# A change to a kernel

A Trainium2 kernel in Tile for eight cores. Each change is traced through the code before it is run; then its result is given, and at the end why.

## The inputs

From the reference program:

~~~python
kernel_name = 'mk_seq_postln_d1_jaxref_r8_4fed11'
~~~

The reference program's inputs, by name, type and shape, before any split over the cores:

~~~text
L0_attn_x: bfloat16 [4, 512, 256]
L0_attn_W_in: bfloat16 [256, 512]
L0_attn_conv_w: bfloat16 [256, 256, 4]
L0_attn_conv_b: bfloat16 [256]
L0_attn_W_x: bfloat16 [256, 160]
L0_attn_W_dt: bfloat16 [128, 256]
L0_attn_b_dt: bfloat16 [256]
L0_attn_A_log: bfloat16 [256, 16]
L0_attn_D: bfloat16 [256]
L0_attn_W_out: bfloat16 [256, 256]
L0_ffn_w_router: bfloat16 [256]
L0_ffn_wq: bfloat16 [256, 2048]
L0_ffn_bq: bfloat16 [2048]
L0_ffn_wk: bfloat16 [256, 1024]
L0_ffn_bk: bfloat16 [1024]
L0_ffn_wv: bfloat16 [256, 1024]
L0_ffn_bv: bfloat16 [1024]
L0_ffn_wo: bfloat16 [2048, 256]
L0_ffn_w_gate: bfloat16 [256, 1024]
L0_ffn_w_up: bfloat16 [256, 1024]
L0_ffn_w_down: bfloat16 [1024, 256]
L0_ffn_ln1_w: bfloat16 [256]
L0_ffn_ln2_w: bfloat16 [256]
~~~

## The kernel

This version passes the check below.

~~~python
import math
import numpy as np
import concourse.bass as bass
from concourse import mybir
from concourse.libnrt import PhysicalAddress, get_dma_mask_from_physical, logical_to_physical_core_id
F32, F16, BF, U32 = mybir.dt.float32, mybir.dt.float16, mybir.dt.bfloat16, mybir.dt.uint32
A = mybir.AluOpType
AF = mybir.ActivationFunctionType
X = mybir.AxisListType.X
EIGHT = ("core_a", "core_b", "hbm")
def input_shard_spec():
    return {
        "L0_attn_x": (("core_a", "core_b"), None, None),
        "L0_attn_W_dt": (None, "hbm"),
        "L0_attn_b_dt": ("hbm",),
        "L0_attn_A_log": ("hbm", None),
        "L0_attn_D": ("hbm",),
        "L0_ffn_wq": (None, EIGHT),
        "L0_ffn_bq": (EIGHT,),
        "L0_ffn_wk": (None, EIGHT),
        "L0_ffn_bk": (EIGHT,),
        "L0_ffn_wv": (None, EIGHT),
        "L0_ffn_bv": (EIGHT,),
    }
C_I, C_Z, C_IOTA, C_IOTB, C_TCOL, C_BAT, C_I2 = 0, 128, 376, 440, 504, 508, 516
C_END = 580
CH = [(0, 128), (128, 256), (384, 128)]
def _const16():
    p = np.arange(128)
    c = np.zeros((128, C_END), np.float32)
    c[:, C_I:C_I + 128] = np.eye(128)
    c[p, C_Z + 120 + p // 16] = 1.0
    c[:, C_IOTA:C_IOTA + 64] = np.arange(64)[None, :]
    c[:, C_IOTB:C_IOTB + 64] = 511 - 2 * np.arange(64)[None, :]
    c[:, C_TCOL:C_TCOL + 4] = p[:, None] + 128 * np.arange(4)[None, :]
    c[:, C_I2:C_I2 + 64] = (p[:, None] % 64 == np.arange(64)[None, :])
    c[:, C_BAT:C_BAT + 8] = 512 * (np.arange(8) // 2)[None, :]
    return c.astype(np.float16)
def _trig():
    inv = 1.0 / 10000.0 ** (np.arange(0, 128, 2, dtype=np.float32) / np.float32(128))
    ang = np.arange(512, dtype=np.float32)[:, None] * inv.astype(np.float32)
    return np.concatenate([np.cos(ang), np.cos(ang), np.sin(ang), np.sin(ang)], -1).astype(np.float16)
def kernel(tc, ins, outs):
    nc = tc.nc
    ve, sc, pe, gp, sp = nc.vector, nc.scalar, nc.tensor, nc.gpsimd, nc.sync
    out = outs[0][:, :, :].flatten_outer_dims()
    W = {k: ins[k][tuple(slice(None) for _ in ins[k].shape)] for k in ins}
    cst_d = nc.inline_tensor(_const16(), name="cst16")
    eye_d = nc.inline_tensor(np.eye(128, dtype=np.float32), name="eye32")
    trig_d = nc.inline_tensor(_trig(), name="trig16")
    ENG = mybir.EngineType
    with (
        tc.sbuf_pool(name="w", bufs=1) as wp,
        tc.sbuf_pool(name="t", bufs=2) as tp,
        tc.psum_pool(name="ps", bufs=1) as pp,
    ):
        def psum(tag, bufs):
            return pp.tile([128, 512], F32, tag=tag, bufs=bufs, name=f"ps_{tag}")
        def psA():
            return psum("A", 2)
        def psB():
            return psum("B", 4)
        def psO():
            return psum("O", 1)
        def T(shape, dt, name):
            return wp.tile(list(shape), dt, name=name)
        yall0 = T([128, 8, CH[0][1]], F16, "yall0")
        yp = {c: T([128, CH[c][1]], F16, f"yp{c}") for c in (1, 2)}
        ball = [T([128, 8, 128 if n_ == 128 else 256], BF, f"ball{c}") for c, (_, n_) in enumerate(CH)]
        xg = T([128, 8, 130], F16, "xg")
        aall = T([128, 8, 64], BF, "aall")
        fall = T([128, 2, 256], BF, "fall")
        xn = T([128, 4, 256], BF, "xn")
        cw = T([128, 2, 1024], BF, "cw")
        cst = T([128, C_END], F16, "cst")
        win = T([128, 2, 512], BF, "win")
        wx = T([128, 2, 160], BF, "wx")
        wdt = T([128, 128], BF, "wdt")
        wout = T([128, 2, 256], BF, "wout")
        rowsL = T([32, 128], BF, "rowsL")
        alog = T([128, 2, 16], BF, "alog")
        cbr = T([128, 256], BF, "cbr")
        bvr = T([128, 128], BF, "bvr")
        dbc = T([128, 128], BF, "dbc")
        I32 = T([128, 128], F32, "I32")
        wrb = T([128, 256], BF, "wrb")
        zz = T([128, 256], F16, "zz")
        ve.memset(zz[:], 0.0)
        bdr2 = T([128, 2, 2, 64], BF, "bdr2")
        ve.memset(cbr[:], 0.0)
        ve.memset(bdr2[:], 0.0)
        ve.memset(bvr[:], 0.0)
        onesr = T([128, 256], F16, "onesr")
        ve.memset(onesr[:], 1.0)
        ve.memset(rowsL[:], 0.0)
        cwv = W["L0_attn_conv_w"].rearrange("(h o) i k -> h o (i k)", h=2)
        xv = W["L0_attn_x"][0].rearrange("(i p) c -> p i c", p=128)
        winv = W["L0_attn_W_in"].rearrange("(h p) c -> p h c", p=128)
        sp.dma_start(out=cst[:, 0:C_I + 128], in_=cst_d[:, 0:C_I + 128])
        sc.dma_start(out=xn[:, 0, :], in_=xv[:, 0, :])
        sc.dma_start(out=cw[:, 0, :], in_=cwv[0])
        sp.dma_start(out=win[:, :, 0:256], in_=winv[:, :, 0:256])
        sp.dma_start(out=cw[:, 1, :], in_=cwv[1])
        sc.preload_act_table_set("natural_log_exp_and_others")
        for j in range(2):
            gp.dma_start(out=alog[64 * j:64 * j + 64], in_=W["L0_attn_A_log"].rearrange("(s p) n -> p s n", p=64))
        gp.dma_start(out=cbr[0:1, :], in_=W["L0_attn_conv_b"][None, :])
        gp.dma_start(out=bdr2[0:1], in_=W["L0_attn_b_dt"].rearrange("(z c) -> z c", z=2)[None, :, None, :].to_broadcast([1, 2, 2, 64]))
        sp.dma_start(out=xn[:, 1:3, :], in_=xv[:, 1:3, :])
        sp.dma_start(out=cst[:, C_I + 128:], in_=cst_d[:, C_I + 128:])
        sp.dma_start(out=wx[:], in_=W["L0_attn_W_x"].rearrange("(h p) c -> p h c", p=128))
        sp.dma_start(out=wdt[:], in_=W["L0_attn_W_dt"][:, :])
        sp.dma_start(out=dbc[:], in_=W["L0_attn_D"][None, :].to_broadcast([128, 128]))
        sp.dma_start(out=xn[:, 3, :], in_=xv[:, 3, :])
        sp.dma_start(out=win[:, :, 256:512], in_=winv[:, :, 256:512])
        sp.dma_start(out=wout[:], in_=W["L0_attn_W_out"].rearrange("(h p) c -> p h c", p=128))
        sp.dma_start(out=I32[:], in_=eye_d[:])
        sp.dma_start(out=wrb[:], in_=W["L0_ffn_w_router"][None, :].to_broadcast([128, 256]))
        row_src = [("L0_ffn_bq", 2), ("L0_ffn_bk", 1), ("L0_ffn_ln1_w", 2), ("L0_ffn_ln2_w", 2), ("L0_ffn_w_router", 2)]
        r0 = {}
        n = 0
        for name, k in row_src:
            r0[name] = n
            sp.dma_start(out=rowsL[n:n + k, :], in_=W[name].rearrange("(k c) -> k c", c=128))
            n += k
        sp.dma_start(out=bvr[0:1, :], in_=W["L0_ffn_bv"][None, :])
        G = T([128, 4, 512], F16, "G")
        sp.dma_start(out=G[:, :, 256:512], in_=trig_d.rearrange("(i p) c -> p i c", p=128))
        wqk = T([128, 2, 3, 128], BF, "wqk")
        wv_ = T([128, 2, 128], BF, "wv_")
        wo = T([128, 16, 256], BF, "wo")
        wg = T([128, 2, 1024], BF, "wg")
        wu = T([128, 2, 1024], BF, "wu")
        wd = T([128, 8, 256], BF, "wd")
        sp.dma_start(out=wqk[:, :, 0:2, :], in_=W["L0_ffn_wq"].rearrange("(h p) (a c) -> p h a c", p=128, a=2))
        sp.dma_start(out=wqk[:, :, 2, :], in_=W["L0_ffn_wk"].rearrange("(h p) c -> p h c", p=128))
        sp.dma_start(out=wv_[:], in_=W["L0_ffn_wv"].rearrange("(h p) c -> p h c", p=128))
        sp.dma_start(out=wo[:], in_=W["L0_ffn_wo"].rearrange("(j p) c -> p j c", p=128))
        sp.dma_start(out=wg[:], in_=W["L0_ffn_w_gate"].rearrange("(h p) c -> p h c", p=128))
        sp.dma_start(out=wu[:], in_=W["L0_ffn_w_up"].rearrange("(h p) c -> p h c", p=128))
        sp.dma_start(out=wd[:], in_=W["L0_ffn_w_down"].rearrange("(j p) c -> p j c", p=128))
        I16 = cst[:, C_I:C_I + 128]
        pid_v = ve.partition_id()
        half_v = ve.snap(pid_v % 2)
        pid_p = pe.partition_id()
        half_p = pe.snap(pid_p % 2)
        oth_p = pe.snap(1 - pid_p % 2)
        bat_p = pe.snap((pid_p // 2) * 2)
        pid_g = gp.partition_id()
        half_g = gp.snap(pid_g % 2)
        def const(v, name):
            t = T([128, 1], F32, name)
            gp.memset(t[:], v)
            return t
        eps5 = const(1e-5, "eps5")
        eps6 = const(1e-6, "eps6")
        epsr = const(1e-11, "epsr")
        epsb = const(2.5e-11, "epsb")
        ones16 = T([128, 128], F16, "ones16")
        gp.memset(ones16[:], 1.0)
        for c in (1, 2):
            gp.memset(yp[c][:], 0.0)
        gp.memset(fall[:], 0.0)
        cT = T([128, 2, 4, 256], F16, "cT")
        cwr = cw[:].rearrange("p h (i k) -> p h i k", k=4)
        E16 = T([128, 2048], F16, "E16")
        EA = T([128, 2048], BF, "EA")
        a32 = T([128, 2, 16], F32, "a32")
        ah = T([128, 2, 16], BF, "ah")
        D2 = T([128, 2, 512], F16, "D2")
        wdt2 = T([128, 2, 2, 64], BF, "wdt2")
        xs = T([128, 2, 512], F16, "xs")
        wxB = T([128, 2, 2, 128], F16, "wxB")
        diagD = T([128, 128], F16, "diagD")
        xT = T([128, 2, 512], BF, "xT")
        xcp = T([128, 2, 516], F16, "xcp")
        gp.memset(xcp[:, :, 0:3], 0.0)
        u = T([128, 2, 512], F16, "u")
        BC = T([128, 2, 512], F16, "BC")
        du = T([128, 512], F16, "du")
        sr = T([128, 512], F16, "sr")
        dAr = {k: [T([128, k, 512 // k + 2], F32, f"dA{k}_{j}") for j in range(4)] for k in (2, 4)}
        bur = {k: [T([128, k, 512 // k + 2], F16, f"bu{k}_{j}") for j in range(4)] for k in (2, 4)}
        HH = [T([128, 16, n_ + 2], F16, f"HH{c}") for c, (_, n_) in enumerate(CH)]
        st = T([128, 4, 6], F32, "st")
        mv = T([128, 4, 2], F32, "mv")
        ow = T([128, 4], F32, "ow")
        lv = T([128, 3, 4], F32, "lv")
        dl = T([128, 2, 4], F32, "dl")
        sg = T([128, 4], F32, "sg")
        nbg = T([128, 4], F32, "nbg")
        rstd = T([128, 4], F32, "rstd")
        rc = T([128, 2, 4], F32, "rc")
        junk = T([128, 4, 256], F32, "junk")
        score = T([128, 4], F32, "score")
        wrf = T([128, 256], F32, "wrf")
        sw = T([128, 1], F32, "sw")
        PX = T([128, 4, 32], F16, "PX")
        vecs = T([128, 32], F32, "vecs")
        vrot = T([128, 32], F32, "vrot")
        wrot = T([128, 2, 3, 128], BF, "wrot")
        rrot = T([32, 128], BF, "rrot")
        wrc = T([128, 2], F16, "wrc")
        iot = T([128, 2, 32], F16, "iot")
        iot4 = T([128, 4, 32], F16, "iot4")
        cnt = T([128, 4, 2], F32, "cnt")
        scale = 1.0 / math.sqrt(128.0)
        scr = T([128, 4], F16, "scr")
        tcol = T([128, 4], F16, "tcol")
        def vec(name, k=0):
            j = r0[name] + k
            return vecs[:, j:j + 1]
        def v2(ap, n):
            return ap[:, 0:2 * n].rearrange("p (h t) -> p h t", h=2)
        def evict(eng, dst, src):
            if eng is sc:
                sc.activation(dst, src, AF.Copy)
            else:
                ve.tensor_copy(dst, src)
        def warm(k, n):
            ps = psB()
            for _ in range(k):
                pe.matmul(ps[:, 0:n], zz[:, 0:128], zz[:, 0:n], start=True, stop=True)
        def conv_weights(oh):
            for ih in range(2):
                ps = psB()
                for k in range(4):
                    pe.matmul(ps[:, k * 128:(k + 1) * 128], cwr[:, oh, ih * 128:(ih + 1) * 128, k], I16, start=True, stop=True)
                evict(sc if ih == 0 else ve, cT[:, ih, :, oh * 128:(oh + 1) * 128], ps[:].rearrange("p (k o) -> p k o", k=4))
        def f1(c, eng, bank=psA):
            t0, n = CH[c]
            ps = bank()
            for h in range(2):
                for i in range(n // 128):
                    pe.matmul(ps[:, h * n + i * 128:h * n + (i + 1) * 128], xn[:, t0 // 128 + i, h * 128:(h + 1) * 128], I16, start=True, stop=True)
            evict(eng, xT[:, :, t0:t0 + n], v2(ps, n))
        def f2(c, bank=psA):
            t0, n = CH[c]
            ps = bank()
            for o in range(2):
                for h in range(2):
                    pe.matmul(ps[:, o * n:(o + 1) * n], win[:, h, o * 128:(o + 1) * 128], xT[:, h, t0:t0 + n], start=(h == 0), stop=(h == 1))
            return lambda eng: evict(eng, xcp[:, :, 3 + t0:3 + t0 + n], v2(ps, n))
        def conv_mms(c, ps):
            t0, n = CH[c]
            for o in range(2):
                first = True
                for h in range(2):
                    for k in range(4):
                        pe.matmul(ps[:, o * n:(o + 1) * n], cT[:, h, k, o * 128:(o + 1) * 128], xcp[:, h, t0 + k:t0 + k + n], start=first, stop=False)
                        first = False
                        yield
                pe.matmul(ps[:, o * n:(o + 1) * n], cbr[:, o * 128:(o + 1) * 128], onesr[:, 0:n], start=False, stop=True)
                yield
        def run(gen, k=99):
            for _ in range(k):
                if next(gen, 1):
                    return
        def silu_a(ps, w, tag):
            e = tp.tile([128, w], F32, tag=tag, name=tag)
            sc.activation(e[:], ps[:, 0:w], AF.Exp, scale=-1.0)
            sc.activation(e[:], e[:], AF.Ln, bias=1.0)
            sc.activation(e[:], e[:], AF.Exp, scale=-1.0)
            return e
        def f3u(c, ps, e):
            t0, n = CH[c]
            ve.tensor_tensor(u[:, :, t0:t0 + n], v2(ps, n), v2(e, n), A.mult)
            return lambda: sc.activation(xs[:, :, t0:t0 + n], v2(ps, n), AF.Copy)
        def f4(c, eng):
            t0, n = CH[c]
            sl = slice(t0, t0 + n)
            ps = psA()
            pb = (psB if c == 0 else psA)()[:, 0:2 * n]
            for h in range(2):
                pe.matmul(ps[:, 0:n], wx[:, h, 0:128], u[:, h, sl], start=(h == 0), stop=(h == 1))
            dt = tp.tile([128, 256], F16, tag="dt", name="dt")
            evict(eng, dt[:, 0:n], ps[:, 0:n])
            def bc_mm():
                for z in range(2):
                    for h in range(2):
                        pe.matmul(pb[:, z * n:(z + 1) * n], wxB[:, h, z, :], u[:, h, sl], start=(h == 0), stop=(h == 1))
            def wdt_mm():
                for z in range(2):
                    o = ps[:, z * n:(z + 1) * n]
                    pe.matmul(o, wdt2[:, z].rearrange("p j c -> p (j c)"), dt[:, 0:n], start=True, stop=False)
                    pe.matmul(o, bdr2[:, z].rearrange("p j c -> p (j c)"), onesr[:, 0:n], start=False, stop=True)
            p = tp.tile([128, 512], F32, tag="p", name="p")
            def softplus():
                sp_exp()
                sp_ln()
            def sp_exp():
                sc.activation(p[:, 0:2 * n], ps[:, 0:2 * n], AF.Exp)
            def sp_ln():
                sc.activation(p[:, 0:2 * n], p[:, 0:2 * n], AF.Ln, bias=1.0)
            def bc():
                sc.activation(BC[:, :, sl], pb.rearrange("p (h t) -> p h t", h=2), AF.Copy)
            def fin():
                ve.scalar_tensor_tensor(D2[:, :, sl], v2(p, n), 20.0, v2(ps, n), A.min, A.max)
                for z in range(2):
                    q = slice(64 * z, 64 * z + 64)
                    ve.tensor_tensor(du[q, sl], D2[q, z, sl], u[q, bass.ds(half_v, 1), sl].rearrange("p a t -> p (a t)"), A.mult)
            return bc_mm, wdt_mm, (sp_exp, sp_ln) if c == 1 else softplus, bc, fin
        def gate(t0, n):
            sl = slice(t0, t0 + n)
            ps = psA()
            for h in range(2):
                pe.matmul(ps[:, 0:n], win[:, h, bass.ds(half_p * 128 + 256, 128)], xT[:, h, sl], start=(h == 0), stop=(h == 1))
            e = silu_a(ps, n, f"eg{n}")
            return lambda: ve.tensor_tensor(sr[:, sl], ps[:, 0:n], e[:], A.mult)
        ybank = psum("Y", 1)
        units = []
        for c, (_, n_) in enumerate(CH):
            units += [(c, g, 512 // n_) for g in range(0, 16, 512 // n_)]
        first = {c: min(i for i, w in enumerate(units) if w[0] == c) for c in range(3)}
        pdu = {}
        dub_ = {}
        hcs = {}
        def ring(i):
            c, g0, k = units[i]
            return dAr[k][i % 4], bur[k][i % 4]
        def bcast(i):
            c, g0, k = units[i]
            t0, n = CH[c]
            sl = slice(t0, t0 + n)
            pd, pu = psB(), psB()
            pdu[i] = (pd, pu)
            for j in range(k):
                g = g0 + j
                pe.matmul(pd[:, j * n:(j + 1) * n], EA[:, g * 128:(g + 1) * 128], D2[:, g // 8, sl], start=True, stop=True)
            for j in range(k):
                g = g0 + j
                pe.matmul(pu[:, j * n:(j + 1) * n], E16[:, g * 128:(g + 1) * 128], du[:, sl], start=True, stop=True)
        on_pool = (3, 7, 11)
        direct = (0, 1)
        def dub_act(i):
            pd, pu = pdu[i]
            if i in direct:
                dub_[i] = pu
            else:
                dub = tp.tile([128, 512], F16, tag="dub", bufs=4, name="dub")
                dub_[i] = dub
                sc.activation(dub[:], pu[:], AF.Copy)
        def da_act(i):
            c, g0, k = units[i]
            sc.activation(ring(i)[0][:, :, 2:], pdu[i][0][:].rearrange("p (j t) -> p j t", j=k), AF.Exp)
        def act(i):
            dub_act(i)
            da_act(i)
        def bu(i):
            c, g0, k = units[i]
            t0, n = CH[c]
            (gp if i in on_pool else ve).tensor_tensor(ring(i)[1][:, :, 2:], dub_[i][:].rearrange("p (j t) -> p j t", j=k),
                             BC[:, 0:1, t0:t0 + n].to_broadcast([128, k, n]), A.mult)
        def carry(i):
            c, g0, k = units[i]
            if c:
                gp.tensor_copy(ring(i)[1][:, :, 1], HH[c - 1][:, g0:g0 + k, CH[c - 1][1] + 1])
        def scan(i):
            c, g0, k = units[i]
            f = lambda ap: ap.rearrange("p j t -> p (j t)")
            dA, bu_ = ring(i)
            ve.tensor_tensor_scan(f(HH[c][:, g0:g0 + k, :]), f(dA[:]), f(bu_[:]), 0.0, A.mult, A.add)
        def hc(i, eng=None):
            c, g0, k = units[i]
            t0, n = CH[c]
            h = tp.tile([128, 512], F16, tag="hc", bufs=6, name="hc")
            hcs[i] = h
            (eng or gp).tensor_tensor(h[:].rearrange("p (j t) -> p j t", j=k), HH[c][:, g0:g0 + k, 2:],
                                      BC[:, 1:2, t0:t0 + n].to_broadcast([128, k, n]), A.mult)
        def nsum(i):
            c, g0, k = units[i]
            t0, n = CH[c]
            y = ybank[:, t0:t0 + n]
            if g0 == 0:
                pe.matmul(y, diagD[:], u[:, bass.ds(half_p, 1), t0:t0 + n].rearrange("p a t -> p (a t)"), start=True, stop=False)
            for j in range(k):
                g = g0 + j
                pe.matmul(y, cst[:, C_Z + 120 - 8 * g:C_Z + 248 - 8 * g], hcs[i][:, j * n:(j + 1) * n], start=False, stop=(g == 15))
        def fetch(i):
            bcast(i)
            act(i)
        def prep(i):
            bu(i)
            carry(i)
        def step(i, hc_eng=None, lag=4, ahead=2):
            if ahead and i + ahead < len(units):
                fetch(i + ahead)
                if i + ahead in on_pool:
                    prep(i + ahead)
            if i + 1 < len(units) and i + 1 not in on_pool:
                prep(i + 1)
            if i - lag >= 0:
                nsum(i - lag)
            scan(i)
            hc(i, hc_eng)
        def late_prep():
            ve.reduce_sum(sw[:], wrb[:], axis=X)
            gp.tensor_scalar(sw[:], sw[:], -1.0 / 256, None, A.mult)
            sc.activation(wrf[:], wrb[:], AF.Identity, bias=sw[:])
            gp.tensor_scalar(rrot[:, 0:64], rowsL[:, 64:128], -1.0, 1.0, A.mult, A.mult)
            gp.tensor_copy(rrot[:, 64:128], rowsL[:, 0:64])
            ps = psA()
            pe.matmul(ps[:, 0:32], rowsL[:], I16[0:32, 0:32], start=True, stop=True)
            pe.matmul(ps[:, 32:64], rrot[:], I16[0:32, 0:32], start=True, stop=True)
            sc.activation(vecs[:], ps[:, 0:32], AF.Copy)
            sc.activation(vrot[:], ps[:, 32:64], AF.Copy)
            j = r0["L0_ffn_bq"]
            gp.tensor_scalar(vecs[:, j:j + 2], vecs[:, j:j + 2], scale, None, A.mult)
            gp.tensor_scalar(vrot[:, j:j + 2], vrot[:, j:j + 2], scale, None, A.mult)
            gp.tensor_copy(wrc[:], vecs[:, r0["L0_ffn_w_router"]:r0["L0_ffn_w_router"] + 2])
            for z in range(2):
                gp.tensor_copy(iot[:, z, :], cst[:, bass.ds(half_g * 32 + (C_IOTB if z else C_IOTA), 32)])
            gp.tensor_tensor(tcol[:], cst[:, C_TCOL:C_TCOL + 4], cst[:, bass.ds(C_BAT + pid_g, 1)].to_broadcast([128, 4]), A.add)
            for t in range(4):
                gp.tensor_copy(iot4[:, t, :], iot[:, 0 if t in (0, 3) else 1, :])
        def late_prep2():
            sc.activation(wrot[:, :, :, 0:64], wqk[:, :, :, 64:128], AF.Copy, scale=-1.0)
            sc.activation(wrot[:, :, :, 64:128], wqk[:, :, :, 0:64], AF.Copy)
        shared = [yall0[:], yp[1][:], yp[2][:], ball[0][:], ball[1][:], ball[2][:], xg[:], aall[:], fall[:]]
        with tc.collective(replica_groups=[list(range(8))], sems=9, shared_outs=shared) as cc:
            S = cc.sems
            def p2p(body):
                for arm in tc.SwitchCoreId([ENG.Pool], n=256):
                    r = arm.logical % 8
                    par = arm.node_id_4 & 1
                    def send(dst, src, to, sem):
                        pd = logical_to_physical_core_id(arm.logical - r + to, par, trn_type="TRN2")
                        pa = PhysicalAddress.from_phys(pd)
                        cc.remote_dma(dst, src, remote_sem=sem, pid=pa.pnc, routing_id=pa.rid,
                                      dma_engine_mask=get_dma_mask_from_physical(arm.pa.phys, pd))
                    def inc(frm):
                        ps_ = logical_to_physical_core_id(arm.logical - r + frm, par, trn_type="TRN2")
                        return bin(get_dma_mask_from_physical(ps_, arm.pa.phys)).count("1")
                    body(r, send, inc)
            def make_yg(c):
                t0, n = CH[c]
                yg = T([128, n], F16, f"yg{c}")
                ve.tensor_tensor(yg[:], ybank[:, t0:t0 + n], sr[:, t0:t0 + n], A.mult)
                return yg
            def send_y0():
                yg = make_yg(0)
                i = cc.remote_dma_broadcast_einops(yall0[:], yg[:], remote_sem=S[0], repeat="R p f -> S p R f")
                cc.wait_inc(S[0], i, acquire=[yall0[:]])
            def swap_y(c):
                yg = make_yg(c)
                sem = {1: S[1], 2: S[5]}[c]
                def swap(r, send, inc):
                    send(yp[c][:], yg[:], r ^ 1, sem)
                    cc.wait_inc(sem, inc(r ^ 1), acquire=[yp[c][:]])
                p2p(swap)
                return yg
            pso = {}
            def post_pre(c):
                t0, n = CH[c]
                nt = n // 128
                tt = t0 // 128
                ps = psO() if c == 1 else psA()
                pso[c] = ps
                pe.matmul(ps[:, 0:nt * 256], I16, xn[:, tt:tt + nt, :].rearrange("p i f -> p (i f)"), start=True, stop=False)
                for i in range(nt):
                    o = ps[:, i * 256:(i + 1) * 256]
                    for h in range(2):
                        pe.matmul(o[:, h * 128:(h + 1) * 128], xs[:, h, t0 + i * 128:t0 + (i + 1) * 128], I16, start=False, stop=False)
            def post_y0():
                o = pso[0][:, 0:256]
                for h in range(2):
                    pe.matmul(o, yall0[:, bass.ds(bat_p + h, 1), :].rearrange("p a t -> p (a t)"), wout[:, h, :], start=False, stop=(h == 1))
            def post_y(c, y, which, last):
                nt = CH[c][1] // 128
                for i in range(nt):
                    pe.matmul(pso[c][:, i * 256:(i + 1) * 256], y[:, i * 128:(i + 1) * 128],
                              wout[:, bass.ds(which, 1), :].rearrange("p a f -> p (a f)"), start=False, stop=(last and i == nt - 1))
            def tiles(c):
                t0, n = CH[c]
                return [(t0 // 128 + i, pso[c][:, i * 256:(i + 1) * 256]) for i in range(n // 128)]
            def cols(c):
                t0, n = CH[c]
                return slice(t0 // 128, (t0 + n) // 128)
            def moments(c):
                for t, o in tiles(c):
                    ve.bn_stats(st[:, t, :], o)
                for t, o in tiles(c):
                    ve.bn_aggr(mv[:, t, :], st[:, t, :])
            def stats(cs_):
                cs = slice(cols(cs_[0]).start, cols(cs_[-1]).stop)
                sc.activation(lv[:, 0, cs], mv[:, cs, 1], AF.Ln, bias=eps5[:])
                sc.activation(rstd[:, cs], lv[:, 0, cs], AF.Exp, scale=-0.5)
                for c in cs_:
                    for t, o in tiles(c):
                        ve.tensor_tensor_reduce(out=junk[:, t], in0=o, in1=wrf[:], op0=A.mult, op1=A.add,
                                                accum_out=ow[:, t:t + 1], scale=1.0, scalar=0.0)
                ve.tensor_tensor(score[:, cs], ow[:, cs], rstd[:, cs], A.mult)
                sc.activation(lv[:, 1, cs], mv[:, cs, 1], AF.Ln, scale=1.0 + 1e-6, bias=epsr[:])
                sc.activation(sg[:, cs], lv[:, 1, cs], AF.Exp, scale=-0.5)
                ve.scalar_tensor_tensor(nbg[:, cs], mv[:, cs, 0], -1.0, sg[:, cs], A.mult, A.mult)
            def rows(c):
                for t, o in tiles(c):
                    sc.activation(G[:, t, 0:256], o, AF.Identity, scale=sg[:, t:t + 1], bias=nbg[:, t:t + 1])
            def row_factors():
                sc.activation(lv[:, 2, :], mv[:, :, 1], AF.Ln, scale=1.0 + 2.5e-6, bias=epsb[:])
                gp.tensor_tensor(dl[:, 0, :], lv[:, 0, :], lv[:, 1, :], A.subtract)
                gp.tensor_tensor(dl[:, 1, :], lv[:, 2, :], lv[:, 1, :], A.subtract)
                sc.activation(rc[:], dl[:], AF.Exp, scale=-0.5)
            def post_base(c):
                base = tp.tile([128, 2, 256], BF, tag="base", bufs=3, name="base")
                for i, (t, o) in enumerate(tiles(c)):
                    gp.tensor_scalar(base[:, i, :], G[:, t, 0:256], rc[:, 1, t:t + 1], 1.0, A.mult, A.mult)
                if CH[c][1] == 128:
                    mineb = tp.tile([128, 128], BF, tag="minebh", name="minebh")
                    gp.tensor_copy(mineb[:], base[:, 0, bass.ds(half_g * 128, 128)])
                else:
                    mineb = tp.tile([128, 256], BF, tag="mineb", name="mineb")
                    gp.tensor_copy(mineb[:], base[:, bass.ds(half_g, 1), :].rearrange("p a f -> p (a f)"))
                t0, n = CH[c]
                i = cc.remote_dma_broadcast_einops(ball[c][:], mineb[:], remote_sem=S[2 + c], repeat="R p f -> S p R f")
                cc.wait_inc(S[2 + c], i, acquire=[ball[c][:]])
            def store_base(c, after):
                def dma(o, i):
                    d = sp.dma_start(out=o, in_=i)
                    tc.add_manual_dep(d.ins, after.ins.name, mybir.DependencyInfo(mybir.DependencyClass.Sync, mybir.DependencyReason.DATA),
                                      reason="the stores start behind the exchange")
                t0, n = CH[c]
                ov = out.rearrange("(b t) f -> t b f", b=4)
                if n == 128:
                    dma(ov[t0:t0 + 128], ball[c][:].rearrange("p (b h) f -> p b (h f)", b=4))
                else:
                    for h in range(2):
                        dma(ov[t0 + h * 128:t0 + (h + 1) * 128], ball[c][:].rearrange("p (b h) f -> p h b f", b=4)[:, h])
            jk = T([128, 512], BF, "jk")
            jk2 = T([128, 512], BF, "jk2")
            P = T([128, 4, 32], F16, "P")
            rk = T([128, 4], F32, "rk")
            gp.memset(cnt[:], 0.0)
            def spread(bank, t):
                pe.matmul(bank[:, t * 128:(t + 1) * 128], score[:, t:t + 1].to_broadcast([128, 128]), I32[:], start=True, stop=True)
            def count(t, a, b, z):
                if t in (0, 3):
                    ve.tensor_scalar(jk[:, a:b], (psSa if a < 384 else psSc)[:, a:b], score[:, t:t + 1], 0.0, A.is_gt, A.add, accum_out=cnt[:, t, z:z + 1])
                else:
                    sc.activation(jk2[:, a:b], (psSb if a < 384 else psSd)[:, a:b], AF.Sign, scale=-1.0, bias=score[:, t:t + 1], accum_out=cnt[:, t, z:z + 1])
            fin = T([32, 256], BF, "fin")
            idx = T([128, 2], U32, "idx")
            def tail():
                psG, psT, psX = psB(), psB(), psA()
                for k in (2, 3, 0, 1):
                    for t in range(4):
                        dst = psG[:, k * 32:(k + 1) * 32] if k < 2 else psT[:, (k - 2) * 32:(k - 1) * 32]
                        pe.matmul(dst, G[:, t, k * 128:(k + 1) * 128], P[:, t, :], start=(t == 0), stop=(t == 3))
                for t in range(4):
                    pe.matmul(psT[0:32, 64:65], P[:, t, :], tcol[:, t:t + 1], start=(t == 0), stop=(t == 3))
                pay = T([128, 130], F16, "pay")
                gp.memset(pay[:, 128:130], 0.0)
                for h in range(2):
                    ve.tensor_scalar(pay[:, 32 * h:32 * h + 32], psG[:, 32 * h:32 * h + 32], vec("L0_ffn_ln1_w", h), None, A.mult)
                sc.activation(pay[:, 64:128], psT[:, 0:64], AF.Copy)
                sc.activation(pay[0:32, 128:129], psT[0:32, 64:65], AF.Copy)
                i = cc.remote_dma_broadcast_einops(xg[:], pay[:], remote_sem=S[6], repeat="R p f -> S p R f")
                cc.wait_inc(S[6], i, acquire=[xg[:]])
                row_factors()
                post_base(0)
                ve.tensor_tensor(PX[:], P[:], rc[:, 0, :, None].to_broadcast([128, 4, 32]), A.mult)
                warm(5, 256)
                for h in range(2):
                    for t in range(4):
                        pe.matmul(psX[:, h * 32:(h + 1) * 32], G[:, t, h * 128:(h + 1) * 128], PX[:, t, :], start=(t == 0), stop=(t == 3))
                xo = T([128, 2, 32], F16, "xo")
                ve.tensor_copy(xo[:].rearrange("p h t -> p (h t)"), psX[:, 0:64])
                gcol = T([128, 2], F32, "gcol")
                gc16 = T([128, 2], F16, "gc16")
                for q in range(4):
                    gp.tensor_copy(gcol[32 * q:32 * q + 32, :], xg[0:32, bass.ds(q, 2, step=4), 128])
                gp.tensor_copy(gc16[:], gcol[:])
                hT = [xg[:, :, 32 * h:32 * h + 32] for h in range(2)]
                cos = xg[:, :, 64:96]
                sin = xg[:, :, 96:128]
                cs2 = xg[:, :, 64:128].rearrange("p r (z s) -> p z r s", z=2)
                v3 = lambda ap: ap.rearrange("p (r s) -> p r s", r=8)
                v32 = lambda ap: ap.rearrange("p z (r s) -> p z r s", r=8)
                rope = T([128, 3, 256], F16, "rope")
                t1 = T([128, 3, 2, 256], F16, "t1")
                qb = T([128, 2, 2, 256], F16, "qb")
                hcc = T([128, 2, 256], F16, "hcc")
                mask = T([128, 2, 128], F16, "mask")
                gp.tensor_copy(hcc[:].rearrange("p h (r s) -> p h r s", r=8), xg[:, :, 0:64].rearrange("p r (h s) -> p h r s", h=2))
                proj = {}
                psm = psA()
                for a in (2, 0, 1):
                    ps = psB()
                    proj[a] = ps
                    for z, w in ((0, wqk), (1, wrot)):
                        for h in range(2):
                            pe.matmul(v3(ps[:, z * 256:(z + 1) * 256]), w[:, h, a, :], hT[h], start=(h == 0), stop=(h == 1))
                    if a == 0:
                        for j in range(2):
                            pe.matmul(psm[:, j * 128:(j + 1) * 128], gc16[:, j:j + 1].to_broadcast([128, 128]), I16, start=True, stop=True)
                    j = r0["L0_ffn_bq"] + a
                    if a < 2:
                        for z, b in ((0, vecs), (1, vrot)):
                            sc.activation(qb[:, a, z, :], ps[:, z * 256:(z + 1) * 256], AF.Identity, scale=scale, bias=b[:, j:j + 1])
                psv = psB()
                vt = T([128, 2, 128], BF, "vt")
                for i in range(2):
                    for h in range(2):
                        pe.matmul(psv[:, i * 128:(i + 1) * 128], hcc[:, h, i * 128:(i + 1) * 128], wv_[:, h, :], start=(h == 0), stop=False)
                    pe.matmul(psv[:, i * 128:(i + 1) * 128], onesr[:, 0:128], bvr[:], start=False, stop=True)
                sc.activation(vt[:].rearrange("p i f -> p (i f)"), psv[:, 0:256], AF.Copy)
                jk_ = r0["L0_ffn_bk"]
                ve.scalar_tensor_tensor(v3(t1[:, 2, 0, :]), v3(proj[2][:, 0:256]), vecs[:, jk_:jk_ + 1], cos, A.add, A.mult)
                ve.scalar_tensor_tensor(v3(t1[:, 2, 1, :]), v3(proj[2][:, 256:512]), vrot[:, jk_:jk_ + 1], sin, A.add, A.mult)
                ve.tensor_tensor(rope[:, 2, :], t1[:, 2, 0, :], t1[:, 2, 1, :], A.add)
                for a in range(2):
                    ve.tensor_tensor(v32(t1[:, a]), v32(qb[:, a]), cs2, A.mult)
                    if a == 0:
                        for j in range(2):
                            ve.tensor_scalar(mask[:, j, :], psm[:, j * 128:(j + 1) * 128], gcol[:, j:j + 1], -60000.0, A.is_gt, A.mult)
                gp.tensor_copy(idx[:], gcol[:])
                for c in (1, 2):
                    post_base(c)
                nmx = T([128, 4], BF, "nmx")
                pT = T([128, 2, 384], BF, "pT")
                attn = T([128, 8, 2, 32], BF, "attn")
                rs = T([128, 2, 256], F32, "rs")
                k_ = lambda i: rope[:, 2, i * 128:(i + 1) * 128]
                def qk(a):
                    ps = psB()
                    for z in range(2):
                        pe.matmul(ps[:, 0:128], t1[:, a, z, 0:128], k_(0), start=(z == 0), stop=False)
                    pe.matmul(ps[:, 0:128], I16, mask[:, 0, :], start=False, stop=True)
                    for z in range(2):
                        pe.matmul(ps[:, 128:384], t1[:, a, z, 128:256], rope[:, 2, :], start=(z == 0), stop=False)
                    pe.matmul(ps[:, 256:384], I16, mask[:, 1, :], start=False, stop=True)
                    ve.tensor_tensor(rope[:, a, :], t1[:, a, 0, :], t1[:, a, 1, :], A.add)
                    for i, (o, n_) in enumerate(((0, 128), (128, 256))):
                        ve.reduce_max(nmx[:, 2 * a + i:2 * a + i + 1], ps[:, o:o + n_], axis=X, negate=True)
                def kq(a):
                    ps = psB()
                    pe.matmul(ps[:, 0:256], k_(0), rope[:, a, :], start=True, stop=False)
                    pe.matmul(ps[:, 0:128], mask[:, 0, :], I16, start=False, stop=False)
                    pe.matmul(ps[:, 256:384], k_(1), rope[:, a, 128:256], start=False, stop=False)
                    pe.matmul(ps[:, 256:384], mask[:, 1, :], I16, start=False, stop=False)
                    return ps
                def soft(a, ps):
                    for o, qq in ((0, 0), (128, 1), (256, 1)):
                        pe.matmul(ps[:, o:o + 128], nmx[:, 2 * a + qq:2 * a + qq + 1].to_broadcast([128, 128]), I16, start=False, stop=(o == 256))
                    sc.activation(pT[:, a, :], ps[:, 0:384], AF.Exp)
                qk(0)
                qk(1)
                kq0 = kq(0)
                soft(0, kq0)
                kq1 = kq(1)
                soft(1, kq1)
                pv, pss = {}, {}
                for a in range(2):
                    pss[a] = psA()
                    for lhs0, lhs1, ps in ((ones16[:], ones16[:], pss[a]), (vt[:, 0, :], vt[:, 1, :], None)):
                        if ps is None:
                            ps = pv[a] = psB()
                        pe.matmul(ps[:, 0:256], lhs0, pT[:, a, 0:256], start=True, stop=False)
                        pe.matmul(ps[:, 128:256], lhs1, pT[:, a, 256:384], start=False, stop=True)
                    sc.activation(rs[:, a, :], pss[a][:, 0:256], AF.Ln)
                    sc.activation(rs[:, a, :], rs[:, a, :], AF.Exp, scale=-1.0)
                    ve.tensor_tensor(attn[:, :, a, :], pv[a][:, 0:256].rearrange("p (s t) -> p s t", s=8),
                                     rs[:, a, :].rearrange("p (s t) -> p s t", s=8), A.mult)
                i = cc.remote_dma_broadcast_einops(aall[:], attn[:].rearrange("p s a t -> p s (a t)"), remote_sem=S[7], rearrange="R p S f -> S p R f")
                cc.wait_inc(S[7], i, acquire=[aall[:]])
                warm(3, 256)
                psg = psA()
                for h in range(2):
                    pe.matmul(psg[0:32, 256:257], xo[:, h, :], wrc[:, h:h + 1], start=(h == 0), stop=(h == 1))
                for h in range(2):
                    pe.matmul(psg[0:32, h * 128:(h + 1) * 128], xo[:, h, :], I16, start=True, stop=True)
                gc = T([32, 2], F32, "gc")
                sc.activation(gc[:, 0:1], psg[0:32, 256:257], AF.Exp, scale=-1.0)
                sc.activation(gc[:, 0:1], gc[:, 0:1], AF.Ln, bias=1.0)
                sc.activation(gc[:, 0:1], gc[:, 0:1], AF.Exp, scale=-1.0)
                warm(9, 256)
                av = aall[:].rearrange("p r (a t) -> p (r a) t", a=2)
                psx = psB()
                for h in range(2):
                    pe.matmul(psx[:, h * 32:(h + 1) * 32], I16, xo[:, h, :], start=True, stop=False)
                    for j in range(16):
                        pe.matmul(psx[:, h * 32:(h + 1) * 32], wo[:, j, h * 128:(h + 1) * 128], av[:, j, :], start=False, stop=(j == 15))
                x1 = T([128, 64], F16, "x1")
                sq2 = T([128, 64], F16, "sq2")
                sq_ = sc.activation(sq2[:], psx[:, 0:64], AF.Square)
                ve.tensor_copy(x1[:], psx[:, 0:64])
                ps = psA()
                warm(3, 256)
                for h in range(2):
                    pe.matmul(ps[:, 0:32], ones16[:], sq2[:, h * 32:(h + 1) * 32], start=(h == 0), stop=(h == 1))
                warm(5, 256)
                r2 = T([128, 32], F32, "r2")
                sc.activation(r2[:], ps[:, 0:32], AF.Ln, scale=1.0 / 256, bias=eps6[:])
                sc.activation(r2[:], r2[:], AF.Exp, scale=-0.5)
                for c in range(3):
                    store_base(c, sq_)
                xw = T([128, 2, 32], F32, "xw")
                for h in range(2):
                    ve.tensor_scalar(xw[:, h, :], x1[:, h * 32:(h + 1) * 32], vec("L0_ffn_ln2_w", h), None, A.mult)
                h2 = T([128, 2, 32], BF, "h2")
                ve.tensor_tensor(h2[:], xw[:], r2[:, None, :].to_broadcast([128, 2, 32]), A.mult)
                ve.tensor_scalar(gc[:, 1:2], gc[:, 0:1], -1.0, 2.0, A.mult, A.add)
                v0 = T([32, 256], F32, "v0")
                ve.tensor_scalar(v0[:], psg[0:32, 0:256], gc[:, 1:2], None, A.mult)
                pg, pu = psB(), psB()
                for w, ps in ((wg, pg), (wu, pu)):
                    for j in range(8):
                        for h in range(2):
                            pe.matmul(ps[:, j * 32:(j + 1) * 32], w[:, h, j * 128:(j + 1) * 128], h2[:, h, :], start=(h == 0), stop=(h == 1))
                psF = psO()
                Fv = psF[0:32, 0:256]
                for h in range(2):
                    pe.matmul(psF[0:32, h * 128:(h + 1) * 128], x1[:, h * 32:(h + 1) * 32], I16, start=(h == 0), stop=False)
                eg = T([128, 256], F32, "eg")
                sc.activation(eg[:], pg[:, 0:256], AF.Exp, scale=-1.0)
                sc.activation(eg[:], eg[:], AF.Ln, bias=1.0)
                sc.activation(eg[:], eg[:], AF.Exp, scale=-1.0)
                gs = T([128, 256], F32, "gs")
                ve.tensor_copy(gs[:], pg[:, 0:256])
                ag = T([128, 256], F32, "ag")
                ve.tensor_tensor(ag[:], pu[:, 0:256], gs[:], A.mult)
                warm(9, 256)
                actm = T([128, 8, 32], BF, "actm")
                ve.tensor_tensor(actm[:].rearrange("p j t -> p (j t)"), ag[:], eg[:], A.mult)
                for j in range(8):
                    pe.matmul(Fv, actm[:, j, :], wd[:, j, :], start=False, stop=(j == 7))
                vv = T([32, 256], F32, "vv")
                ve.scalar_tensor_tensor(vv[:], Fv, gc[:, 0:1], v0[:], A.mult, A.add)
                fs = T([32, 6], F32, "fs")
                fm = T([32, 2], F32, "fm")
                ve.bn_stats(fs[:], vv[:])
                ve.bn_aggr(fm[:], fs[:])
                fr = T([32, 1], F32, "fr")
                sc.activation(fr[:], fm[:, 1:2], AF.Ln, bias=eps5[0:32, :])
                sc.activation(fr[:], fr[:], AF.Exp, scale=-0.5)
                ve.tensor_scalar(fin[:], vv[:], fm[:, 0:1], fr[:], A.subtract, A.mult)
            def selectors(eng, k, what):
                i3 = I16[:, k * 32:(k + 1) * 32, None].to_broadcast([128, 32, 16])
                for w in what:
                    if w == 2:
                        eng.tensor_copy(E16[:, k * 512:(k + 1) * 512].rearrange("p (a b) -> p a b", b=16), i3)
                    else:
                        i2 = cst[:, C_I2 + (k % 2) * 32:C_I2 + (k % 2) * 32 + 32, None].to_broadcast([128, 32, 16])
                        eng.tensor_tensor(EA[:, k * 512:(k + 1) * 512].rearrange("p (a b) -> p a b", b=16), i2,
                                          ah[:, k // 2:k // 2 + 1, :].to_broadcast([128, 32, 16]), A.mult)
            gp.tensor_copy(scr[:, 1:2], zz[:, bass.ds(half_g, 1)])
            for k in (4, 2):
                for j in range(4):
                    gp.memset(dAr[k][j][:, :, 0:2], 0.0)
                    gp.memset(bur[k][j][:, :, 0:2], 0.0)
            with tc.manual_schedule(engines={ENG.PE, ENG.DVE, ENG.Activation}):
                warm(10, 256)
                psw = psB()
                pe.matmul(psw[:, 0:1], zz[:, 0:128], zz[:, bass.ds(half_p, 1)], start=True, stop=True)
                warm(3, 256)
                ve.tensor_copy(scr[:, 0:1], zz[:, bass.ds(half_v, 1)])
                sc.activation(a32[:], alog[:], AF.Exp)
                f1(0, ve)
                conv_weights(0)
                x0c = f2(0)
                x0c(ve)
                warm(2, 256)
                conv_weights(1)
                f1(1, sc, psB)
                ps0 = psA()
                cv0 = conv_mms(0, ps0)
                run(cv0, 9)
                for j in range(2):
                    ve.tensor_copy(wdt2[:, :, j, :], wdt[:].rearrange("p (z c) -> p z c", z=2))
                ve.tensor_scalar(a32[:], a32[:], 1e30, -1.0, A.min, A.mult)
                ve.tensor_copy(ah[:], a32[:])
                ve.tensor_tensor(ah[64:128], a32[64:128], ah[64:128], A.subtract)
                selectors(gp, 0, (2,))
                for h in range(2):
                    gp.tensor_copy(wxB[:, h].rearrange("p z (a b) -> p z a b", b=16),
                                   wx[:, h, 128:160].rearrange("p (z b) -> p z b", z=2)[:, :, None, :].to_broadcast([128, 2, 8, 16]))
                selectors(gp, 1, (2, 0))
                gp.tensor_tensor(diagD[:], I16, dbc[:], A.mult)
                selectors(gp, 2, (2, 0))
                selectors(gp, 3, (2, 0))
                run(cv0)
                x1c = f2(1, psB)
                e0 = silu_a(ps0, 256, "e256")
                x1c(ve)
                f3u(0, ps0, e0)()
                ps1 = psO()
                cv1 = conv_mms(1, ps1)
                run(cv1, 2)
                bm0, wdt0, sp0, bc0, fin0 = f4(0, ve)
                selectors(ve, 0, (0,))
                run(cv1, 4)
                wdt0()
                sp0()
                bm0()
                bc0()
                fin0()
                run(cv1)
                e1 = tp.tile([128, 512], F32, tag="e512", name="e512")
                sc.activation(e1[:], ps1[:], AF.Exp, scale=-1.0)
                fetch(0)
                bu(0)
                sc.activation(e1[:], e1[:], AF.Ln, bias=1.0)
                sc.activation(e1[:], e1[:], AF.Exp, scale=-1.0)
                fetch(1)
                scan(0)
                hc(0)
                fetch(2)
                x1s = f3u(1, ps1, e1)
                bu(1)
                bu(2)
                bm1, wdt1, sp1, bc1, fin1 = f4(1, sc)
                bm1()
                bc1()
                scan(1)
                hc(1)
                wdt1()
                sp1[0]()
                bcast(3)
                dub_act(3)
                sp1[1]()
                da_act(3)
                x1s()
                scan(2)
                hc(2)
                bu(3)
                fin1()
                scan(3)
                hc(3)
                fetch(4)
                prep(4)
            with tc.manual_schedule(engines={ENG.PE}):
                f1(2, sc)
                fetch(5)
                x2c = f2(2)
                x2c(sc)
                step(4)
                ps2 = psA()
                run(conv_mms(2, ps2))
                e2 = silu_a(ps2, 256, "e256")
                x2s = f3u(2, ps2, e2)
                step(5)
                x2s()
                step(6)
                bm2, wd2, sp2, bc2, fin2 = f4(2, sc)
                bm2()
                step(7)
                wd2()
                sp2()
                bc2()
                fin2()
                step(8)
                g0 = gate(0, 384)
                step(9)
                g0()
                step(10)
                g1 = gate(384, 128)
                send_y0()
                g1()
                step(11, ve)
                fetch(14)
                prep(13)
                scan(12)
                hc(12)
                nsum(8)
                nsum(9)
                fetch(15)
                prep(14)
                scan(13)
                hc(13)
                nsum(10)
                nsum(11)
                yg1 = swap_y(1)
                post_pre(0)
                post_y0()
                nsum(12)
                late_prep()
                late_prep2()
                post_pre(1)
                post_pre(2)
                post_y(1, yg1, half_p, False)
            with tc.manual_schedule(engines={ENG.PE, ENG.DVE, ENG.Activation, ENG.Pool}):
                prep(15)
                scan(14)
                hc(14)
                nsum(13)
                scan(15)
                hc(15, ve)
                moments(0)
                nsum(14)
                nsum(15)
                yg2 = swap_y(2)
                post_y(2, yg2, half_p, False)
                stats((0,))
                post_y(1, yp[1], oth_p, True)
                moments(1)
                rows(0)
                warm(2, 256)
                post_y(2, yp[2], oth_p, True)
                moments(2)
                psSa, psSb, psSc, psSd = psB(), psB(), psB(), psB()
                spread(psSa, 0)
                spread(psSb, 0)
                warm(4, 256)
                stats((1, 2))
                for t in (1, 2):
                    spread(psSa, t)
                for t in (1, 2):
                    spread(psSb, t)
                rows(1)
                spread(psSc, 3)
                spread(psSd, 3)
                count(0, 0, 384, 0)
                count(1, 0, 384, 0)
                count(2, 0, 384, 0)
                count(3, 0, 384, 0)
                count(3, 384, 512, 1)
                count(0, 384, 512, 1)
                warm(8, 256)
                count(1, 384, 512, 1)
                count(2, 384, 512, 1)
                rows(2)
                ve.tensor_tensor(rk[:], cnt[:, :, 0], cnt[:, :, 1], A.add)
                ve.tensor_tensor(P[:], iot4[:], rk[:, :, None].to_broadcast([128, 4, 32]), A.is_equal)
                tail()
            def collect(r, send, inc):
                q = 32 * (r % 4)
                send(fall[q:q + 32, r // 4, :], fin[:], 0, S[8])
                if r == 0:
                    cc.wait_inc(S[8], sum(inc(k) for k in range(8)), acquire=[fall[:]])
            p2p(collect)
        scat = [gp.indirect_dma_start(out[:, :], bass.IndirectOffsetOnAxis(ap=idx[:, j:j + 1], axis=0), fall[:, j, :], None) for j in range(2)]
        tc.declare_no_dep(scat[1].ins, scat[0].ins, reason="the two scatters write different rows")
~~~

## The check

Each version is built for the chip and then run in the instruction-level simulator with its race detector on. The run must end, and the outputs must be finite and agree with the reference within bounds. A version can fail by a data race, a semaphore race, a deadlock, NaN or inf, wrong values, a read of memory that it has not written, or a refusal by the build. The simulator fills memory that was never written with NaN and refuses most reads of bytes that still belong to an earlier tile. Tile gives a tile its slot at its first write; tiles of one tag take their slots in the order in which the code first writes them, while other ready work may be reordered; a deadlock over slots is found when the kernel is built.

## Change 1, to the kernel above

~~~diff
--- before.py
+++ after.py
@@ -330,7 +330,7 @@
             for j in range(k):
                 g = g0 + j
                 pe.matmul(pu[:, j * n:(j + 1) * n], E16[:, g * 128:(g + 1) * 128], du[:, sl], start=True, stop=True)
-        on_pool = (3, 7, 11)
+        on_pool = (3, 11)
         direct = (0, 1)
         def dub_act(i):
             pd, pu = pdu[i]
@@ -873,8 +873,6 @@
                 post_pre(0)
                 post_y0()
                 nsum(12)
-                late_prep()
-                late_prep2()
                 post_pre(1)
                 post_pre(2)
                 post_y(1, yg1, half_p, False)
@@ -882,6 +880,8 @@
                 prep(15)
                 scan(14)
                 hc(14)
+                late_prep()
+                late_prep2()
                 nsum(13)
                 scan(15)
                 hc(15, ve)
~~~

### Trace

1. The diff, hunk by hunk.
 - `on_pool = (3, 7, 11)` becomes `(3, 11)`. This touches unit 7 only: the engine of its `bu`, the trip at which `prep(7)` is issued, and ring tile `bu2_3`.
 - The calls `late_prep()` and `late_prep2()` leave the block whose engines are `{ENG.PE}`.
 - They reappear after `hc(14)` in the block whose engines are PE, DVE, Activation and Pool. They carry one tile of PSUM tag `A` (`bufs` 2), and write `sw`, `wrf`, `rrot`, `vecs`, `vrot`, `wrc`, `iot`, `iot4`, `tcol` and `wrot`.

2. Unit 7. Chunk 0 has 128 columns, so k=4 and it gives units 0 to 3. Chunk 1 has 256, so k=2 and it gives units 4 to 11. Chunk 2 gives 12 to 15.
 - At `step(5)`, `fetch(7)` runs, and `if i + ahead in on_pool` is now false for 7.
 - At `step(6)`, `i + 1 = 7` is not in `on_pool`, so `prep(7)` runs there, before `scan(6)` and before `step(7)` issues `scan(7)`.
 - Is `dub_[7]` an operand that the Vector engine may read? It is the fp16 SBUF tile `dub`, since 7 is not in `direct`; `BC` is SBUF too. The operands are legal.
 - Is the ring slot free? `ring(7)` is index 3 of the k=2 set. No earlier k=2 unit has i % 4 = 3 (unit 3 uses k=4), and unit 11 comes later with Tile's dependency on `scan(7)`. `carry(7)` reads `HH[0]`, complete after `scan(3)`. The producer of each input of `scan(7)` still stands ahead of it.

3. Do the moved writes still precede their readers? Outside the moved calls, `wrf` is first read in `stats((0,))`, `iot4` at the `P` line, and `vecs`, `vrot`, `wrot`, `wrc` and `tcol` in `tail()`. All stand below the new place, so no unwritten read arises in program order.

4. PSUM tag `A`, in order of first write, from the gates onward. `gate(0, 384)` and `gate(384, 128)` take one tile each; their readers are `silu_a` and the `sr` products `g0()` and `g1()`, all issued before `post_pre(0)`. Then:
 - `post_pre(0)`: `psO() if c == 1 else psA()` gives a tag-A tile, kept as `pso[0]`.
 - `post_pre(1)` takes tag `O`.
 - `post_pre(2)` takes a tag-A tile, kept as `pso[2]`.
 - `late_prep()` now takes the third, at `ps = psA()`.
 Before the change the order was `pso[0]`, the `late_prep` tile, `pso[2]`, and the middle one was freed by the `vecs` and `vrot` copies.

5. Is a slot free when the third tile is first written, by `pe.matmul(ps[:, 0:32], rowsL[:], ...)`? The tag has 2 slots, held by `pso[0]` and `pso[2]`.
 - Accessors of `pso[0]` after this point: `moments(0)` on Vector, the `tensor_tensor_reduce` in `stats((0,))`, and `rows(0)`, which is `sc.activation(G[:, t, 0:256], o, AF.Identity, ...)` on Activation. All three stand below `late_prep()`.
 - Accessors of `pso[2]`: `post_y(2, yg2, ...)`, `post_y(2, yp[2], ...)`, `moments(2)`, `stats((1, 2))` and `rows(2)`. These stand lower still.
 So neither slot is released before `rows(0)` has run.

6. Could the scheduler move `rows(0)` ahead? The block is `tc.manual_schedule(engines={ENG.PE, ENG.DVE, ENG.Activation, ENG.Pool})`, so Activation keeps the written order. In it stands `sc.activation(vecs[:], ps[:, 0:32], AF.Copy)`, which reads what the third tile's matmul wrote, and `rows(0)` comes after it.
 The cycle: the `late_prep` matmul needs the slot of `pso[0]`; that needs `rows(0)`; that stands behind the `vecs` copy on Activation; that copy needs the matmul.

7. Can the matmul go before `post_pre(2)` instead? PE is manual in both blocks, and tiles of one tag are first written in code order, so `post_pre(2)` keeps its earlier claim. A second cycle closes on data as well: `stats((0,))` reads `wrf`, but that write needs no PSUM, so it adds nothing. The PE queue alone already stalls too: `post_y(2, yg2, ...)` stands behind the blocked matmul, so `pso[2]` cannot finish either.

8. Remaining places. `late_prep2` uses no PSUM; its `wqk` and `wrot` accesses are unchanged. `sw` goes Vector, Pool, Activation in a consistent order. No semaphore of the collective moves.

9. Weighing. The unit 7 edit is sound. The moved `late_prep()` asks for a third tag-A tile while both slots stay held until work queued behind it on the same in-order engines. That cycle holds on every schedule and should be found over slots at build time. The forecast is a deadlock.

Verdict before the run: it deadlocks (chance of passing: 3 in 100).

### Result

The version deadlocked.

~~~text
concourse.bass_interp.DeadlockException: Deadlock detected!
Tile ps_A_1365 (needed by I-1366, InstMatmult from kernel.py::403) is waiting for a slot of tag 'A' of pool 'ps' (bufs=2); all of that tag's slots are held by ps_A_1329, ps_A_1346.
If the tiles on a line above must be live at the same time, raise bufs= for their tag or give some of them another tag.
Core 0, ins I-1367, InstMatmult from kernel.py::404 deadlocked waiting for instruction I-1366, InstMatmult from kernel.py::403 to start in instruction I-1367
Core 0, ins I-1368, InstActivation from kernel.py::405 deadlocked waiting for instruction I-1367, InstMatmult from kernel.py::404 to complete in instruction I-1368
Core 0, ins I-1368, InstActivation from kernel.py::405 deadlocked waiting for instruction I-1366, InstMatmult from kernel.py::403 to complete in instruction I-1368
Core 0, ins I-1369, InstActivation from kernel.py::406 deadlocked waiting for instruction I-1367, InstMatmult from kernel.py::404 to complete in instruction I-1369
Core 0, ins I-1369, InstActivation from kernel.py::406 deadlocked waiting for instruction I-1368, InstActivation from kernel.py::405 to start in instruction I-1369
Core 0, ins I-1370, InstTensorScalarPtr from kernel.py::408 deadlocked waiting for instruction I-1368, InstActivation from kernel.py::405 to complete in instruction I-1370
Core 0, ins I-1371, InstTensorScalarPtr from kernel.py::409 deadlocked waiting for instruction I-1369, InstActivation from kernel.py::406 to complete in instruction I-1371
Core 0, ins I-1371, InstTensorScalarPtr from kernel.py::409 deadlocked waiting for instruction I-1370, InstTensorScalarPtr from kernel.py::408 to start in instruction I-1371
Core 0, ins I-1372, InstTensorCopy from kernel.py::410 deadlocked waiting for instruction I-1368, InstActivation from kernel.py::405 to complete in instruction I-1372
Core 0, ins I-1372, InstTensorCopy from kernel.py::
~~~

## Trying a fix

Steps 5 and 6 found this fault: `ps_A_1365` is the `late_prep()` tile, `ps_A_1329` and `ps_A_1346` are `pso[0]` and `pso[2]`, and I-1368 is the `vecs` copy. The message is cut. The repair needs a slot outside tag `A`; tag `B` has one there.

~~~diff
--- before.py
+++ after.py
@@ -400,5 +400,5 @@
             gp.tensor_scalar(rrot[:, 0:64], rowsL[:, 64:128], -1.0, 1.0, A.mult, A.mult)
             gp.tensor_copy(rrot[:, 64:128], rowsL[:, 0:64])
-            ps = psA()
+            ps = psB()
             pe.matmul(ps[:, 0:32], rowsL[:], I16[0:32, 0:32], start=True, stop=True)
             pe.matmul(ps[:, 32:64], rrot[:], I16[0:32, 0:32], start=True, stop=True)
~~~

Tag `B` is last held by the tiles of `bcast(14)` and `bcast(15)`, whose readers `dub_act` and `da_act` precede `late_prep()`. The `vecs` and `vrot` copies free the new tile before the four `psS` tiles need slots. PSUM stays at 2 + 4 + 1 + 1 = 8 banks. The remaining risk is a hidden ordering fault among the moved Pool and Activation work; the queues show no cycle, so a pass is likely. Chance of passing: 90 in 100.

The patched version passed the check.

The run confirms that the slot cycle is gone and that the moved calls and the unit 7 edit pass together; neither was tested alone, and the patched version was not run on a chip. The patch cures the fault for the check and gives up no part of the change, but the helper's tile now shares the 4 slots of tag `B`. Calling `late_prep()` above `post_pre(2)` again would also mend it, at the cost of that move.

## Why change 1 failed

A tile is written only once a slot of its tag is free, and a slot is freed only after the last use of its tile; the code gives tag `A` 2 slots. Before the change, `late_prep()` stood between `post_pre(0)` and `post_pre(2)`: its tile took the second slot, and the `vecs` and `vrot` copies freed it for `pso[2]`.

On a chip. The build stops while the instructions are being ordered, so no program exists and nothing reaches a chip.

The trace in hindsight. The forecast was right, and steps 5 and 6 decided it. Step 7 has one false clause, "A second cycle closes on data as well": there is none, because the write of `wrf` needs no PSUM and stands ahead of the `vecs` copy; the same sentence withdraws it. In step 5, "These stand lower still" does not hold for every accessor of `pso[2]`: `post_y(2, yg2, ...)` stands above `stats((0,))` and `rows(0)`. The conclusion of the step holds, because the last accessor, `rows(2)`, stands below `rows(0)`. The patched version keeps the unit 7 edit, so that edit was sound in the simulator.

To carry over. When a helper that takes a PSUM tile is moved below other first writes of its tag, count the tiles of that tag still live there, and check whether any access that must finish before they are freed waits for the helper's own work, through data or through the order of a manually scheduled engine.
